# DLRM forward pass: embedding lookups, pairwise dot products, top MLP

A Trainium2 kernel in raw Bass, and a series of changes to it. Each change is traced through the code, then its result is given.

The batch of 2048 is cut into 16 tiles; most embedding rows arrive by indirect DMA, are transposed on the tensor engine in `turn` and copied into `vecs` by the scalar engine. Seven tables of 1000 rows are read instead by one-hot matmuls over high and low halves of the table, stored in `picked` and copied into `vecs` by `place_picked`. `products` forms the dot products of a tile, and for each group of tiles the pieces `rows`, `pairs`, `layer1`, `layer2` and `layer3` finish the MLP through two alternating banks of `mlp_ps`. The tensor, vector and scalar queues walk one shared list of pieces, with semaphores between them. The Trainium skill's PSUM page states that matmuls start and complete in program order, that the scalar and vector queues are strict FIFO, and that an increment attached to an engine instruction fires on its completion.

## The inputs

The reference program's inputs, by name, type and shape:

~~~text
r_dense_features: float32 [2048, 128]
ids: int32 [2048, 26]
tbl_0: float32 [1000, 128]
tbl_1: float32 [12500, 128]
tbl_2: float32 [1250, 128]
tbl_3: float32 [125000, 128]
tbl_4: float32 [1250, 128]
tbl_5: float32 [1250, 128]
tbl_6: float32 [1250, 128]
tbl_7: float32 [1000, 128]
tbl_8: float32 [1000, 128]
tbl_9: float32 [12500, 128]
tbl_10: float32 [1000, 128]
tbl_11: float32 [1250, 128]
tbl_12: float32 [1250, 128]
tbl_13: float32 [1250, 128]
tbl_14: float32 [1250, 128]
tbl_15: float32 [1000, 128]
tbl_16: float32 [1250, 128]
tbl_17: float32 [12500, 128]
tbl_18: float32 [12500, 128]
tbl_19: float32 [1250, 128]
tbl_20: float32 [1250, 128]
tbl_21: float32 [1250, 128]
tbl_22: float32 [1000, 128]
tbl_23: float32 [1000, 128]
tbl_24: float32 [1250, 128]
tbl_25: float32 [1250, 128]
W_top1: float32 [607, 512]
b_top1: float32 [512]
W_top2: float32 [512, 256]
b_top2: float32 [256]
W_top3: float32 [256, 1]
~~~

## The kernel

This version passes the check below.

~~~python
from contextlib import ExitStack
import concourse.bass as bass
from concourse import mybir
F32 = mybir.dt.float32
F32R = mybir.dt.float32r
I32 = mybir.dt.int32
ALU = mybir.AluOpType
ACT = mybir.ActivationFunctionType
P = 128
D = 128
QUAD = 32
J = P // QUAD
BANK = 512
BLOCK = 4
E_RING = 10
X_SLOTS = 2
HOT_RING = 4
GATHER_GROUP = 4
HOT_TABLES = [7, 7, 7, 7]
ONE_HOT_ROWS = 1000
ALONE = 0
GROUPS = [4, 4, 4, 2, 2]
def runs(positions):
    out = []
    for i, x in enumerate(positions):
        if out and x == out[-1][1] + out[-1][2]:
            out[-1][2] += 1
        else:
            out.append([i, x, 1])
    return out
def dlrm_kernel(nc, dense, ids, id_columns, tables, w1, b1, w2, b2, w3, out):
    B = dense.shape[0]
    TILES = B // P
    F = len(tables)
    V = F + 1
    PAIRS = V * (V - 1) // 2
    N1, N2 = w2.shape
    M1, M2 = N1 // P, N2 // P
    CH = 3
    PC = PAIRS // CH
    assert PC * CH == PAIRS and PC <= P and sum(GROUPS) == TILES and B == P * TILES
    hot = [f for f in range(F) if tables[f].shape[0] == ONE_HOT_ROWS]
    KR = 125
    KC = ONE_HOT_ROWS // KR
    NH = max(HOT_TABLES)
    BLOCKS = TILES // BLOCK
    assert len(hot) >= NH == HOT_TABLES[0] and len(HOT_TABLES) == BLOCKS
    units = [(n, i) for n in range(BLOCKS) for i in range(HOT_TABLES[n])]
    units_to = [sum(HOT_TABLES[:n]) for n in range(BLOCKS + 1)]
    UNITS = len(units)
    FIRST = units_to[1]
    members = []
    for t in range(TILES):
        arrive = [0] + [f + 1 for f in range(F) if f not in hot[:HOT_TABLES[t // BLOCK]]]
        members.append([arrive[g:g + GATHER_GROUP] for g in range(0, len(arrive), GATHER_GROUP)])
    group_at = [sum(len(m) for m in members[:t]) for t in range(TILES)]
    ring_rows = [0] * E_RING
    gathers_by = []
    for k, m in enumerate(m for tile in members for m in tile):
        ring_rows[k % E_RING] += len(m) - (0 in m)
        gathers_by.append(ring_rows[k % E_RING])
    XW = P * V
    PAD = QUAD - V
    first_pair = [g * (V - 1) - g * (g - 1) // 2 for g in range(V)]
    g_first = [sum(GROUPS[:g]) for g in range(len(GROUPS))]
    g_last = [g_first[g] + GROUPS[g] - 1 for g in range(len(GROUPS))]
    group_of = [g for g, w in enumerate(GROUPS) for _ in range(w)]
    STEPS = UNITS * KC
    def steps_before(t):
        n, k = divmod(t, BLOCK)
        here, then = units_to[min(n + 1, BLOCKS)] * KC, units_to[min(n + 2, BLOCKS)] * KC
        return here + (then - here) * k // BLOCK
    def mixed(picks, others):
        out = []
        for n, piece in enumerate(others):
            out += [piece] + picks[-(-len(picks) * n // len(others)):-(-len(picks) * (n + 1) // len(others))]
        return out if others else list(picks)
    BURSTS = 4
    TURN_AFTER = [0, 1, 1, 2, 3]
    FILLS = [range(r, min(r + J, V - 1)) for r in range(0, V - 1, J)]
    rows_of = lambda g: [("rows", g, r) for r in FILLS]
    pairs_of = lambda g: [("pairs", g, c) for c in range(CH)]
    layer1_of = lambda g: [("layer1", g, m) for m in range(M1)]
    layer2_of = lambda g: [("layer2", g, m) for m in range(M2)]
    layer3_of = lambda g: [("layer3", g, 0)]
    after = {(t, i): [] for t in range(TILES) for i in range(BURSTS)}
    before = {t: [] for t in range(TILES + 1)}
    late = {part: [] for part in ("layer1", "layer2", "layer3")}
    for g, e in enumerate(g_last[:-1]):
        after[e + 1, 0] += rows_of(g)[:4]
        after[e + 1, 1] += rows_of(g)[4:]
        after[e + 1, 2] += pairs_of(g)[:1]
        after[e + 1, 3] += pairs_of(g)[1:]
        layers = layer1_of(g) + layer2_of(g) + layer3_of(g)
        start, end = BURSTS * (e + 2), BURSTS * (g_last[g + 1] + 1) + 2
        for n, part in enumerate(layers):
            t, i = divmod(start + (end - start) * n // len(layers), BURSTS)
            if t < TILES:
                after[t, i].append(part)
            else:
                late[part[0]].append(part)
    g = len(GROUPS) - 1
    before[TILES] = (mixed(late["layer1"], rows_of(g)) + mixed(late["layer2"], pairs_of(g))
                     + mixed(late["layer3"], layer1_of(g)) + layer2_of(g) + layer3_of(g))
    def steps_after(t, i):
        s0, s1 = steps_before(t), steps_before(t + 1)
        return min(s1, s0 - (-(s1 - s0) // BURSTS) * (i + 1))
    def between(t, i):
        picks = [("pick", t, s) for s in range(steps_after(t, i - 1), steps_after(t, i))]
        turns = [("turn", t + 1, g) for g in range(len(members[t + 1])) if TURN_AFTER[g] == i
                 ] if t + 1 < TILES - ALONE else []
        return mixed(picks, mixed(after[t, i], turns))
    def at_first():
        out = []
        for s in range(steps_before(0)):
            out.append(("pick", 0, s))
            out += [("turn", 0, g) for g in range(len(members[0]))
                    if s + 1 == steps_before(0) * (4 * len(members[0]) + 6 * (g + 1)) // (10 * len(members[0]))]
        return out
    def at_start_of(t):
        return before[t] + [("turn", t, g) for g in range(len(members[t]) if TILES - ALONE <= t < TILES else 0)]
    use_at = {}
    for t in range(TILES + 1):
        for piece in before[t] + [x for i in range(BURSTS) for x in after.get((t, i), [])]:
            use_at[piece] = len(use_at)
    ctx = ExitStack()
    with ctx:
        def sb(name, shape, dt=F32):
            return ctx.enter_context(nc.sbuf_tensor(name, shape, dt))
        def sem(name):
            return ctx.enter_context(nc.semaphore(name))
        ident = sb("ident", [P, P])
        ids_sb = sb("ids_sb", [P, TILES * F], I32)
        row_of_i = sb("row_of_i", [P, KC], I32)
        row_of = sb("row_of", [P, KC])
        rows_in = sb("rows_in", [P, E_RING, GATHER_GROUP, D])
        vecs = sb("vecs", [P, X_SLOTS, XW + PAD])
        tab_hi = sb("tab_hi", [P, NH, KC, D], F32R)
        tab_lo = sb("tab_lo", [P, NH, KC, D], F32R)
        id_rows = sb("id_rows", [P, 2, BANK], I32)
        hots = sb("hots", [P, HOT_RING, BANK], F32R)
        picked = sb("picked", [P, 2, NH, BANK])
        gram = sb("gram", [P, V - 1, BLOCK, QUAD])
        pairs_row = sb("pairs_row", [P, J, PAIRS])
        pairs_col = sb("pairs_col", [P, CH, BLOCK, J, QUAD])
        dense_col = sb("dense_col", [P, 3, BLOCK, P])
        w1_dense = sb("w1_dense", [P, 2, N1])
        w1_pairs = sb("w1_pairs", [P, CH, N1])
        w2_sb = sb("w2_sb", [P, M1, N2])
        w3_sb = sb("w3_sb", [P, M2])
        b1_sb = sb("b1_sb", [P, M1])
        b2_sb = sb("b2_sb", [P, M2])
        h1 = sb("h1", [P, M1, BANK])
        h2 = sb("h2", [P, M2, BANK])
        y_sb = sb("y_sb", [P, TILES])
        flat = {"h1": h1[:, :, :].rearrange("p m n -> p (m n)"), "h2": h2[:, :, :].rearrange("p m n -> p (m n)"),
                "gram": gram[:, :, :, :].rearrange("p g k q -> p (g k q)"),
                "pairs_row": pairs_row[:, :, :].rearrange("p j n -> p (j n)")}
        rooms = [("h1", 0), ("h1", 1), ("h2", 0), ("gram", 0), ("gram", 1), ("gram", 2), ("pairs_row", 0)]
        stage = [flat[name][0:KR, n * KC * D:(n + 1) * KC * D] for name, n in rooms]
        turn_ps = ctx.enter_context(nc.psum_tensor("turn_ps", [P, BANK], F32))
        gram_ps = [ctx.enter_context(nc.psum_tensor(f"gram_ps{i}", [P, BANK], F32)) for i in range(2)]
        mlp_ps = [ctx.enter_context(nc.psum_tensor(f"mlp_ps{i}", [P, BANK], F32)) for i in range(2)]
        pick_ps = [ctx.enter_context(nc.psum_tensor(f"pick_ps{i}", [P, BANK], F32)) for i in range(2)]
        ids_ps = ctx.enter_context(nc.psum_tensor("ids_ps", [P, BANK], F32))
        ids_landed = sem("ids_landed")
        landed = [sem(f"landed{s}") for s in range(E_RING)]
        dense_landed = [sem(f"dense_landed{s}") for s in range(2)]
        table_landed = [sem(f"table_landed{i}") for i in range(NH)]
        id_rows_landed = [sem(f"id_rows_landed{s}") for s in range(2)]
        weights_landed = sem("weights_landed")
        ident_ready = sem("ident_ready")
        row_of_made = sem("row_of_made")
        row_of_ready = sem("row_of_ready")
        pads_zero = sem("pads_zero")
        w1_added = sem("w1_added")
        table_hi = sem("table_hi")
        table_lo = sem("table_lo")
        turned = sem("turned")
        turn_taken = sem("turn_taken")
        picks_placed = sem("picks_placed")
        ids_shown = sem("ids_shown")
        hot_made = sem("hot_made")
        hot_used = sem("hot_used")
        pick_taken = sem("pick_taken")
        gram_done = sem("gram_done")
        gram_taken = sem("gram_taken")
        bank_full = [sem(f"bank_full{i}") for i in range(2)]
        bank_taken = [sem(f"bank_taken{i}") for i in range(2)]
        y_stored = sem("y_stored")
        WEIGHT_LOADS = 2 + CH + 4
        block = ctx.enter_context(nc.Block())
        def wait_taken(eng, number):
            eng.wait_ge(bank_taken[number % 2], number // 2 + 1)
        def slot_vecs(t):
            return vecs[:, t % X_SLOTS, 0:XW].rearrange("p (s v) -> p s v", v=V)
        def unit_ids(u):
            n, i = units[u]
            return id_columns[hot[i]:hot[i] + 1, n * BANK:(n + 1) * BANK].to_broadcast([P, BANK])
        def units_shown(t):
            return min(UNITS, -(-min(STEPS, steps_before(t + 1) + HOT_RING) // KC))
        @block.sync
        def _(sp):
            sp.dma_start(ids_sb[:, :], ids.rearrange("(p t) f -> p (t f)", t=TILES)).then_inc(ids_landed, 16)
            def load_dense(t):
                k = group_at[t]
                if k >= E_RING:
                    sp.wait_ge(turned, k - E_RING + 1)
                sp.dma_start(rows_in[:, k % E_RING, 0, :],
                             dense.rearrange("(p t) d -> t p d", t=TILES)[t]).then_inc(dense_landed[t % 2], 16)
            def load_ids(u):
                if u >= 2 and u - 2 < FIRST:
                    sp.wait_ge(hot_made, KC * (u - 1))
                elif u >= 2:
                    sp.wait_ge(ids_shown, u - 2 - FIRST + 1)
                sp.dma_start(id_rows[:, u % 2, :], unit_ids(u)).then_inc(id_rows_landed[u % 2], 16)
            def load_table(i):
                sp.dma_start(stage[i], tables[hot[i]].rearrange("(p c) d -> p (c d)", c=KC)
                             ).then_inc(table_landed[i], 16)
            load_table(0)
            load_ids(0)
            load_ids(1)
            load_table(1)
            load_dense(0)
            for i in range(2, NH):
                load_table(i)
            load_dense(1)
            sp.dma_start(w1_dense[:, 0, :], w1[0:D, :]).then_inc(weights_landed, 16)
            sp.dma_start(w1_dense[:, 1, :], w1[D + PAIRS:2 * D + PAIRS, :]).then_inc(weights_landed, 16)
            for c in range(CH):
                sp.dma_start(w1_pairs[0:PC, c, :], w1[D + c * PC:D + (c + 1) * PC, :]).then_inc(weights_landed, 16)
            sp.dma_start(w2_sb[:, :, :], w2.rearrange("(k p) n -> p k n", p=P)).then_inc(weights_landed, 16)
            sp.dma_start(w3_sb[:, :], w3.rearrange("(k p) n -> p (k n)", p=P),
                         allow_slow_non_contiguous=True).then_inc(weights_landed, 16)
            sp.dma_start(b1_sb[:, :], b1.rearrange("(k p) -> p k", p=P),
                         allow_slow_non_contiguous=True).then_inc(weights_landed, 16)
            sp.dma_start(b2_sb[:, :], b2.rearrange("(k p) -> p k", p=P),
                         allow_slow_non_contiguous=True).then_inc(weights_landed, 16)
            for u in range(2, FIRST):
                load_ids(u)
            u = units_to[1]
            for t in range(TILES):
                while u < units_shown(t):
                    load_ids(u)
                    u += 1
                if t + 2 < TILES:
                    load_dense(t + 2)
            wait_taken(sp, use_at["layer3", len(GROUPS) - 1, 0])
            sp.dma_start(out.rearrange("(p t) n -> p (t n)", t=TILES), y_sb[:, :]).then_inc(y_stored, 16)
            sp.wait_ge(y_stored, 16)
        @block.gpsimd
        def _(pool):
            nc.gpsimd.memset(ident[:, :], 0.0).then_inc(row_of_made, 1)
            pool.wait_ge(row_of_made, 1)
            nc.gpsimd.affine_select(out=ident[:, :], in_=ident[:, :], compare_op=ALU.not_equal, fill=1.0, base=0,
                                    pattern=[[-1, P]], channel_multiplier=1).then_inc(ident_ready, 1)
            nc.gpsimd.iota(row_of_i[:, :], [[1, KC]], base=0, channel_multiplier=KC).then_inc(row_of_made, 1)
            pool.wait_ge(ids_landed, 16)
            for t in range(TILES):
                for g, group in enumerate(members[t]):
                    k = group_at[t] + g
                    if k >= E_RING:
                        pool.wait_ge(turned, k - E_RING + 1)
                    for i, pos in enumerate(group):
                        if pos == 0:
                            continue
                        f = pos - 1
                        nc.gpsimd.indirect_dma_start(
                            rows_in[:, k % E_RING, i, :], None, tables[f],
                            bass.IndirectOffsetOnAxis(ap=ids_sb[:, t * F + f:t * F + f + 1], axis=0),
                        ).then_inc(landed[k % E_RING], 16)
        @block.tensor
        def _(pe):
            def take_bank(number):
                if number >= 2:
                    wait_taken(pe, number - 2)
                return number % 2
            def turn(t, g):
                k = group_at[t] + g
                pe.wait_ge(landed[k % E_RING], 16 * gathers_by[k])
                if g == 0:
                    pe.wait_ge(dense_landed[t % 2], 16 * (t // 2 + 1))
                if k >= 1:
                    pe.wait_ge(turn_taken, k)
                for i in range(len(members[t][g])):
                    mm = nc.tensor.transpose(turn_ps[:, i * P:(i + 1) * P],
                                             rows_in[:, k % E_RING, i, :], ident[:, :])
                mm.then_inc(turned, 1)
            def pick(s):
                u, c = divmod(s, KC)
                i = units[u][1]
                if u < NH and c == 0:
                    pe.wait_ge(table_lo, i + 1)
                    pe.wait_ge(table_hi, i + 1)
                if c == 0 and u >= 2:
                    pe.wait_ge(pick_taken, u - 1)
                pe.wait_ge(hot_made, s + 1)
                nc.tensor.matmul(pick_ps[u % 2][:, :], tab_hi[0:KR, i, c, :], hots[0:KR, s % HOT_RING, :],
                                 start=(c == 0), stop=False)
                nc.tensor.matmul(pick_ps[u % 2][:, :], tab_lo[0:KR, i, c, :], hots[0:KR, s % HOT_RING, :],
                                 start=False, stop=(c == KC - 1)).then_inc(hot_used, 1)
            def products(t, i):
                flat = vecs[:, t % X_SLOTS, :]
                h, q0 = divmod(i * QUAD // BURSTS, QUAD // 2)
                if i == 0:
                    pe.wait_ge(turn_taken, group_at[t] + len(members[t]))
                    pe.wait_ge(picks_placed, t + 1)
                if t >= 1 and q0 == 0:
                    pe.wait_ge(gram_taken, 2 * (t - 1) + h + 1)
                for q in range(q0, q0 + QUAD // BURSTS):
                    for j in range(J):
                        s = QUAD * j + QUAD // 2 * h + q
                        mm = nc.tensor.matmul(gram_ps[h][QUAD * j:QUAD * (j + 1), q * V:(q + 1) * V],
                                              flat[:, s * V:s * V + QUAD], flat[:, s * V:(s + 1) * V],
                                              start=True, stop=True)
                if q == QUAD // 2 - 1:
                    mm.then_inc(gram_done, 1)
            def rows(g, fill):
                w = GROUPS[g] * QUAD
                if fill[0] == 0:
                    pe.wait_ge(gram_taken, 2 * (g_last[g] + 1))
                b = take_bank(use_at["rows", g, fill])
                for i, f in enumerate(fill):
                    mm = nc.tensor.transpose(mlp_ps[b][0:w, i * P:(i + 1) * P],
                                             gram[:, f, 0:GROUPS[g], :].rearrange("p k q -> p (k q)"), ident[:, :])
                mm.then_inc(bank_full[b], 1)
            def pairs(g, c):
                w = GROUPS[g] * QUAD
                if c == 0:
                    wait_taken(pe, use_at["rows", g, FILLS[-1]])
                b = take_bank(use_at["pairs", g, c])
                for j in range(J):
                    mm = nc.tensor.transpose(mlp_ps[b][0:PC, j * w:(j + 1) * w],
                                             pairs_row[0:w, j, c * PC:(c + 1) * PC], ident[0:w, 0:w])
                mm.then_inc(bank_full[b], 1)
            def layer1(g, m):
                n = GROUPS[g] * P
                if g == 0 and m == 0:
                    pe.wait_ge(w1_added, 1)
                    pe.wait_ge(weights_landed, 16 * WEIGHT_LOADS)
                if m == 0:
                    pe.wait_ge(turn_taken, group_at[g_last[g]] + 1)
                    wait_taken(pe, use_at["pairs", g, CH - 1])
                b = take_bank(use_at["layer1", g, m])
                nc.tensor.matmul(mlp_ps[b][:, 0:n], w1_dense[:, 0, m * P:(m + 1) * P],
                                 dense_col[:, g % 3, 0:GROUPS[g], :].rearrange("p k s -> p (k s)"),
                                 start=True, stop=False)
                for c in range(CH):
                    mm = nc.tensor.matmul(
                        mlp_ps[b][:, 0:n], w1_pairs[0:PC, c, m * P:(m + 1) * P],
                        pairs_col[0:PC, c, 0:GROUPS[g], :, :].rearrange("p k j q -> p (k j q)"),
                        start=False, stop=(c == CH - 1))
                mm.then_inc(bank_full[b], 1)
            def layer2(g, m):
                n = GROUPS[g] * P
                b = take_bank(use_at["layer2", g, m])
                for k in range(M1):
                    wait_taken(pe, use_at["layer1", g, k])
                    mm = nc.tensor.matmul(mlp_ps[b][:, 0:n], w2_sb[:, k, m * P:(m + 1) * P], h1[:, k, 0:n],
                                          start=(k == 0), stop=(k == M1 - 1))
                mm.then_inc(bank_full[b], 1)
            def layer3(g, _):
                b = take_bank(use_at["layer3", g, 0])
                for m in range(M2):
                    wait_taken(pe, use_at["layer2", g, m])
                for k in range(GROUPS[g]):
                    for m in range(M2):
                        mm = nc.tensor.matmul(mlp_ps[b][:, k:k + 1], h2[:, m, k * P:(k + 1) * P], w3_sb[:, m:m + 1],
                                              start=(m == 0), stop=(m == M2 - 1))
                mm.then_inc(bank_full[b], 1)
            share = {"pick": lambda t, s: pick(s), "turn": turn, "rows": rows, "pairs": pairs, "layer1": layer1,
                     "layer2": layer2, "layer3": layer3}
            pe.wait_ge(ident_ready, 1)
            pe.wait_ge(pads_zero, X_SLOTS)
            for name, x, y in at_first():
                share[name](x, y)
            for t in range(TILES):
                for name, x, y in at_start_of(t):
                    share[name](x, y)
                for i in range(BURSTS):
                    products(t, i)
                    for name, x, y in between(t, i):
                        share[name](x, y)
            for name, x, y in at_start_of(TILES):
                share[name](x, y)
        @block.vector
        def _(dve):
            def bank_ready(number):
                dve.wait_ge(bank_full[number % 2], number // 2 + 1)
                return number % 2
            def low_half(i):
                dve.wait_ge(table_landed[i], 16)
                dve.wait_ge(table_hi, i + 1)
                nc.vector.tensor_tensor(tab_lo[0:KR, i, :, :].rearrange("p c d -> p (c d)"), stage[i],
                                        tab_hi[0:KR, i, :, :].rearrange("p c d -> p (c d)"),
                                        ALU.subtract).then_inc(table_lo, 1)
            def hot(s):
                u, c = divmod(s, KC)
                if c == 0:
                    if u < FIRST:
                        dve.wait_ge(id_rows_landed[u % 2], 16 * (u // 2 + 1))
                    else:
                        dve.wait_ge(ids_shown, u - FIRST + 1)
                if c == HOT_RING and u + 1 < NH:
                    low_half(u + 1)
                if s >= HOT_RING:
                    dve.wait_ge(hot_used, s - HOT_RING + 1)
                nc.vector.tensor_scalar(hots[0:KR, s % HOT_RING, :], (id_rows[:, u % 2, :] if u < FIRST else ids_ps[:, :])[0:KR, :], row_of[0:KR, c:c + 1], None,
                                        ALU.is_equal).then_inc(hot_made, 1)
            def take_products(t, h):
                g = group_of[t]
                k = t - g_first[g]
                dve.wait_ge(gram_done, 2 * t + h + 1)
                nc.vector.tensor_copy(
                    gram[:, :, k, QUAD // 2 * h:QUAD // 2 * (h + 1)].rearrange("p g q -> p q g"),
                    gram_ps[h][:, 0:QUAD // 2 * V].rearrange("p (q g) -> p q g", g=V)[:, :, 0:V - 1],
                ).then_inc(gram_taken, 1)
            def rows(g, fill):
                w = GROUPS[g] * QUAD
                b = bank_ready(use_at["rows", g, fill])
                for i, f in enumerate(fill):
                    src = mlp_ps[b][0:w, i * P:(i + 1) * P].rearrange("p (j v) -> p j v", j=J)
                    op = nc.vector.tensor_copy(
                        pairs_row[0:w, :, first_pair[f]:first_pair[f] + V - 1 - f], src[:, :, f + 1:V])
                op.then_inc(bank_taken[b], 1)
            def pairs(g, c):
                w = GROUPS[g]
                b = bank_ready(use_at["pairs", g, c])
                nc.vector.tensor_copy(
                    pairs_col[0:PC, c, 0:w, :, :].rearrange("p k j q -> p j k q"),
                    mlp_ps[b][0:PC, 0:J * w * QUAD].rearrange("p (j k q) -> p j k q", j=J, q=QUAD),
                ).then_inc(bank_taken[b], 1)
            def pick(t, s):
                if s + HOT_RING < STEPS:
                    hot(s + HOT_RING)
            share = {"pick": pick, "rows": rows, "pairs": pairs}
            def do_share(pieces):
                for name, x, y in pieces:
                    if name in share:
                        share[name](x, y)
            for s in range(X_SLOTS):
                nc.vector.memset(vecs[:, s, XW:XW + PAD], 0.0).then_inc(pads_zero, 1)
            dve.wait_ge(row_of_made, 2)
            nc.vector.tensor_copy(row_of[:, :], row_of_i[:, :]).then_inc(row_of_ready, 1)
            dve.wait_ge(row_of_ready, 1)
            low_half(0)
            for s in range(HOT_RING):
                hot(s)
            do_share(at_first())
            dve.wait_ge(weights_landed, 16 * WEIGHT_LOADS)
            nc.vector.tensor_tensor(w1_dense[:, 0, :], w1_dense[:, 0, :], w1_dense[:, 1, :],
                                    ALU.add).then_inc(w1_added, 1)
            for t in range(TILES):
                do_share(at_start_of(t))
                for i in range(BURSTS):
                    do_share(between(t, i))
                    if (i + 1) % (BURSTS // 2) == 0:
                        take_products(t, i // (BURSTS // 2))
            do_share(at_start_of(TILES))
        @block.scalar
        def _(act):
            def high_half(i):
                act.wait_ge(table_landed[i], 16)
                nc.scalar.copy(tab_hi[0:KR, i, :, :].rearrange("p c d -> p (c d)"), stage[i]).then_inc(table_hi, 1)
            def show_ids(u):
                act.wait_ge(id_rows_landed[u % 2], 16 * (u // 2 + 1))
                act.wait_ge(hot_made, KC * u)
                nc.scalar.copy(ids_ps[:, :], id_rows[:, u % 2, :]).then_inc(ids_shown, 1)
            def take_pick(u):
                n, i = units[u]
                act.wait_ge(hot_used, KC * (u + 1))
                if n >= 2:
                    act.wait_ge(picks_placed, BLOCK * (n - 1))
                nc.scalar.copy(picked[:, n % 2, i, :], pick_ps[u % 2][:, :]).then_inc(pick_taken, 1)
            def pick(t, s):
                ahead = s + HOT_RING
                u, c = divmod(s, KC)
                if ahead % KC == 0 and FIRST * KC <= ahead < STEPS:
                    show_ids(ahead // KC)
                if c == KC - 1:
                    take_pick(u)
                    if u < FIRST - 1:
                        place_picked(0, range(u, u + 1))
                if c == 0 and u + 2 < NH:
                    high_half(u + 2)
            def take_turned(t, g):
                g_of, slot = group_of[t], slot_vecs(t)
                if t >= X_SLOTS and g == 0:
                    act.wait_ge(gram_done, 2 * (t - X_SLOTS + 1))
                act.wait_ge(turned, group_at[t] + g + 1)
                if g == 0:
                    nc.scalar.copy(dense_col[:, g_of % 3, t - g_first[g_of], :], turn_ps[:, 0:P])
                for i, pos, n in runs(members[t][g]):
                    op = nc.scalar.copy(slot[:, :, pos:pos + n].rearrange("p s v -> p v s"),
                                        turn_ps[:, i * P:(i + n) * P].rearrange("p (v s) -> p v s", v=n))
                op.then_inc(turn_taken, 1)
            def place_picked(t, which):
                n, k = divmod(t, BLOCK)
                if not which:
                    return
                act.wait_ge(pick_taken, units_to[n] + which[-1] + 1)
                for i, pos, m in runs([hot[i] + 1 for i in which]):
                    i += which[0]
                    op = nc.scalar.copy(slot_vecs(t)[:, :, pos:pos + m].rearrange("p s v -> p v s"),
                                        picked[:, n % 2, i:i + m, k * P:(k + 1) * P])
                if which[-1] == HOT_TABLES[n] - 1:
                    op.then_inc(picks_placed, 1)
            def bank_ready(number):
                act.wait_ge(bank_full[number % 2], number // 2 + 1)
                return number % 2
            def layer1(g, m):
                n = GROUPS[g] * P
                if g == 0 and m == 0:
                    act.wait_ge(table_lo, NH)
                    act.wait_ge(weights_landed, 16 * WEIGHT_LOADS)
                b = bank_ready(use_at["layer1", g, m])
                nc.scalar.activation(h1[:, m, 0:n], mlp_ps[b][:, 0:n], ACT.Relu,
                                     bias=b1_sb[:, m:m + 1]).then_inc(bank_taken[b], 1)
            def layer2(g, m):
                n = GROUPS[g] * P
                b = bank_ready(use_at["layer2", g, m])
                nc.scalar.activation(h2[:, m, 0:n], mlp_ps[b][:, 0:n], ACT.Relu,
                                     bias=b2_sb[:, m:m + 1]).then_inc(bank_taken[b], 1)
            def layer3(g, _):
                b = bank_ready(use_at["layer3", g, 0])
                nc.scalar.copy(y_sb[:, g_first[g]:g_first[g] + GROUPS[g]],
                               mlp_ps[b][:, 0:GROUPS[g]]).then_inc(bank_taken[b], 1)
            share = {"pick": pick, "turn": take_turned, "layer1": layer1, "layer2": layer2, "layer3": layer3}
            def do_share(pieces):
                for name, x, y in pieces:
                    if name in share:
                        share[name](x, y)
            high_half(0)
            high_half(1)
            do_share(at_first())
            place_picked(0, range(FIRST - 1, FIRST))
            for t in range(TILES):
                do_share(at_start_of(t))
                if TILES - ALONE <= t:
                    place_picked(t, range(HOT_TABLES[-1]))
                placed = 0
                for i in range(BURSTS):
                    do_share(between(t, i))
                    if i >= BURSTS - 2 and t + 1 < TILES - ALONE:
                        n, k = divmod(t + 1, BLOCK)
                        done = HOT_TABLES[n] if k else steps_after(t, i) // KC - units_to[n]
                        place_picked(t + 1, range(placed, done))
                        placed = done
            do_share(at_start_of(TILES))
def kernel(**inputs):
    import numpy as np
    import concourse.bacc as bacc
    from concourse.bass_utils import run_bass_kernel_spmd
    nc = bacc.Bacc("TRN2", target_bir_lowering=False, num_devices=1)
    arrays = {}
    def dram_in(name, a):
        a = np.ascontiguousarray(a)
        arrays[name] = a
        return nc.dram_tensor(name, a.shape, mybir.dt.from_np(a.dtype), kind="ExternalInput").ap()
    ids = np.asarray(inputs["ids"])
    B, F = ids.shape
    tiles = B // P
    dense = dram_in("dense", inputs["r_dense_features"])
    ids_ap = dram_in("ids", ids)
    id_columns = dram_in("id_columns", ids.reshape(P, tiles, F).transpose(2, 1, 0).reshape(F, B))
    tables = [dram_in(f"tbl_{f}", inputs[f"tbl_{f}"]) for f in range(F)]
    weights = [dram_in(n, inputs[n]) for n in ("W_top1", "b_top1", "W_top2", "b_top2", "W_top3")]
    out = nc.dram_tensor("y", (B, 1), F32, kind="ExternalOutput").ap()
    dlrm_kernel(nc, dense, ids_ap, id_columns, tables, *weights, out)
    r = run_bass_kernel_spmd(nc, [arrays], core_ids=[0])
    return r.results[0]["y"]
~~~

## The check

Each version is built for the chip and then run in the instruction-level simulator with its race detector on. The run must end, and the outputs must be finite and agree with the reference within bounds. A version can fail by a data race (a PSUM bank conflict among them), a semaphore race, a deadlock, NaN or inf, wrong values, a read of memory that it has not written, or a refusal by the build. The simulator fills memory that was never written with NaN and refuses most reads of bytes that still belong to an earlier tile.

## Change 1, to the kernel above

This one passes the check and is taken as given; a later change starts from it.

~~~diff
--- before.py
+++ after.py
@@ -19,7 +19,7 @@
 HOT_TABLES = [7, 7, 7, 7]
 ONE_HOT_ROWS = 1000
 ALONE = 0
-GROUPS = [4, 4, 4, 2, 2]
+GROUPS = [4, 4, 4, 4]
 def runs(positions):
     out = []
     for i, x in enumerate(positions):
@@ -70,13 +70,7 @@
         n, k = divmod(t, BLOCK)
         here, then = units_to[min(n + 1, BLOCKS)] * KC, units_to[min(n + 2, BLOCKS)] * KC
         return here + (then - here) * k // BLOCK
-    def mixed(picks, others):
-        out = []
-        for n, piece in enumerate(others):
-            out += [piece] + picks[-(-len(picks) * n // len(others)):-(-len(picks) * (n + 1) // len(others))]
-        return out if others else list(picks)
     BURSTS = 4
-    TURN_AFTER = [0, 1, 1, 2, 3]
     FILLS = [range(r, min(r + J, V - 1)) for r in range(0, V - 1, J)]
     rows_of = lambda g: [("rows", g, r) for r in FILLS]
     pairs_of = lambda g: [("pairs", g, c) for c in range(CH)]
@@ -85,30 +79,33 @@
     layer3_of = lambda g: [("layer3", g, 0)]
     after = {(t, i): [] for t in range(TILES) for i in range(BURSTS)}
     before = {t: [] for t in range(TILES + 1)}
-    late = {part: [] for part in ("layer1", "layer2", "layer3")}
-    for g, e in enumerate(g_last[:-1]):
-        after[e + 1, 0] += rows_of(g)[:4]
-        after[e + 1, 1] += rows_of(g)[4:]
-        after[e + 1, 2] += pairs_of(g)[:1]
-        after[e + 1, 3] += pairs_of(g)[1:]
-        layers = layer1_of(g) + layer2_of(g) + layer3_of(g)
-        start, end = BURSTS * (e + 2), BURSTS * (g_last[g + 1] + 1) + 2
-        for n, part in enumerate(layers):
-            t, i = divmod(start + (end - start) * n // len(layers), BURSTS)
-            if t < TILES:
-                after[t, i].append(part)
+    for g, e in enumerate(g_last):
+        left = TILES - 1 - e
+        if left >= 4:
+            after[e + 1, 0] += rows_of(g)[:4]
+            after[e + 1, 1] += rows_of(g)[4:]
+            after[e + 1, 2] += pairs_of(g)[:1]
+            after[e + 1, 3] += pairs_of(g)[1:]
+            if left > 4:
+                places = [(e + 2, 0), (e + 2, 2), (e + 3, 0), (e + 3, 2), (e + 4, 0), (e + 4, 2), (e + 5, 3)]
             else:
-                late[part[0]].append(part)
-    g = len(GROUPS) - 1
-    before[TILES] = (mixed(late["layer1"], rows_of(g)) + mixed(late["layer2"], pairs_of(g))
-                     + mixed(late["layer3"], layer1_of(g)) + layer2_of(g) + layer3_of(g))
+                places = [(e + 2, 0), (e + 2, 1), (e + 2, 2), (e + 2, 3), (e + 3, 1), (e + 3, 2), (e + 3, 3)]
+            for place, part in zip(places, layer1_of(g) + layer2_of(g) + layer3_of(g)):
+                after[place].append(part)
+        else:
+            before[e + 1] += rows_of(g) + pairs_of(g) + layer1_of(g) + layer2_of(g) + layer3_of(g)
+    def mixed(picks, others):
+        out = []
+        for n, piece in enumerate(others):
+            out += [piece] + picks[len(picks) * n // len(others):len(picks) * (n + 1) // len(others)]
+        return out if others else list(picks)
     def steps_after(t, i):
         s0, s1 = steps_before(t), steps_before(t + 1)
         return min(s1, s0 - (-(s1 - s0) // BURSTS) * (i + 1))
     def between(t, i):
         picks = [("pick", t, s) for s in range(steps_after(t, i - 1), steps_after(t, i))]
-        turns = [("turn", t + 1, g) for g in range(len(members[t + 1])) if TURN_AFTER[g] == i
-                 ] if t + 1 < TILES - ALONE else []
+        turns = [("turn", t + 1, g) for g in range(2 * i, 2 * i + 2)
+                 if t + 1 < TILES - ALONE and g < len(members[t + 1])]
         return mixed(picks, mixed(after[t, i], turns))
     def at_first():
         out = []
@@ -178,7 +175,7 @@
         table_lo = sem("table_lo")
         turned = sem("turned")
         turn_taken = sem("turn_taken")
-        picks_placed = sem("picks_placed")
+        vecs_ready = sem("vecs_ready")
         ids_shown = sem("ids_shown")
         hot_made = sem("hot_made")
         hot_used = sem("hot_used")
@@ -303,8 +300,7 @@
                 flat = vecs[:, t % X_SLOTS, :]
                 h, q0 = divmod(i * QUAD // BURSTS, QUAD // 2)
                 if i == 0:
-                    pe.wait_ge(turn_taken, group_at[t] + len(members[t]))
-                    pe.wait_ge(picks_placed, t + 1)
+                    pe.wait_ge(vecs_ready, t + 1)
                 if t >= 1 and q0 == 0:
                     pe.wait_ge(gram_taken, 2 * (t - 1) + h + 1)
                 for q in range(q0, q0 + QUAD // BURSTS):
@@ -339,11 +335,11 @@
                     pe.wait_ge(w1_added, 1)
                     pe.wait_ge(weights_landed, 16 * WEIGHT_LOADS)
                 if m == 0:
-                    pe.wait_ge(turn_taken, group_at[g_last[g]] + 1)
+                    pe.wait_ge(vecs_ready, g_last[g] + 1)
                     wait_taken(pe, use_at["pairs", g, CH - 1])
                 b = take_bank(use_at["layer1", g, m])
                 nc.tensor.matmul(mlp_ps[b][:, 0:n], w1_dense[:, 0, m * P:(m + 1) * P],
-                                 dense_col[:, g % 3, 0:GROUPS[g], :].rearrange("p k s -> p (k s)"),
+                                 dense_col[:, g % 2, 0:GROUPS[g], :].rearrange("p k s -> p (k s)"),
                                  start=True, stop=False)
                 for c in range(CH):
                     mm = nc.tensor.matmul(
@@ -470,7 +466,7 @@
                 n, i = units[u]
                 act.wait_ge(hot_used, KC * (u + 1))
                 if n >= 2:
-                    act.wait_ge(picks_placed, BLOCK * (n - 1))
+                    act.wait_ge(vecs_ready, BLOCK * (n - 1))
                 nc.scalar.copy(picked[:, n % 2, i, :], pick_ps[u % 2][:, :]).then_inc(pick_taken, 1)
             def pick(t, s):
                 ahead = s + HOT_RING
@@ -489,7 +485,7 @@
                     act.wait_ge(gram_done, 2 * (t - X_SLOTS + 1))
                 act.wait_ge(turned, group_at[t] + g + 1)
                 if g == 0:
-                    nc.scalar.copy(dense_col[:, g_of % 3, t - g_first[g_of], :], turn_ps[:, 0:P])
+                    nc.scalar.copy(dense_col[:, g_of % 2, t - g_first[g_of], :], turn_ps[:, 0:P])
                 for i, pos, n in runs(members[t][g]):
                     op = nc.scalar.copy(slot[:, :, pos:pos + n].rearrange("p s v -> p v s"),
                                         turn_ps[:, i * P:(i + n) * P].rearrange("p (v s) -> p v s", v=n))
@@ -504,7 +500,7 @@
                     op = nc.scalar.copy(slot_vecs(t)[:, :, pos:pos + m].rearrange("p s v -> p v s"),
                                         picked[:, n % 2, i:i + m, k * P:(k + 1) * P])
                 if which[-1] == HOT_TABLES[n] - 1:
-                    op.then_inc(picks_placed, 1)
+                    op.then_inc(vecs_ready, 1)
             def bank_ready(number):
                 act.wait_ge(bank_full[number % 2], number // 2 + 1)
                 return number % 2
~~~

## Change 2, on top of change 1

This one passes the check and is taken as given; some later changes start from it.

~~~diff
--- before.py
+++ after.py
@@ -140,7 +140,7 @@
         gram = sb("gram", [P, V - 1, BLOCK, QUAD])
         pairs_row = sb("pairs_row", [P, J, PAIRS])
         pairs_col = sb("pairs_col", [P, CH, BLOCK, J, QUAD])
-        dense_col = sb("dense_col", [P, 3, BLOCK, P])
+        dense_col = sb("dense_col", [P, 2, BLOCK, P])
         w1_dense = sb("w1_dense", [P, 2, N1])
         w1_pairs = sb("w1_pairs", [P, CH, N1])
         w2_sb = sb("w2_sb", [P, M1, N2])
~~~

## Change 3, on top of change 2

~~~diff
--- before.py
+++ after.py
@@ -97,7 +97,7 @@
     def mixed(picks, others):
         out = []
         for n, piece in enumerate(others):
-            out += [piece] + picks[len(picks) * n // len(others):len(picks) * (n + 1) // len(others)]
+            out += picks[len(picks) * n // len(others):len(picks) * (n + 1) // len(others)] + [piece]
         return out if others else list(picks)
     def steps_after(t, i):
         s0, s1 = steps_before(t), steps_before(t + 1)
@@ -106,7 +106,7 @@
         picks = [("pick", t, s) for s in range(steps_after(t, i - 1), steps_after(t, i))]
         turns = [("turn", t + 1, g) for g in range(2 * i, 2 * i + 2)
                  if t + 1 < TILES - ALONE and g < len(members[t + 1])]
-        return mixed(picks, mixed(after[t, i], turns))
+        return mixed(picks, turns + after[t, i])
     def at_first():
         out = []
         for s in range(steps_before(0)):
~~~

The change makes `mixed` emit each share of picks before its piece, and makes `between` list a burst's turns ahead of its `after` pieces. Two things are to be checked: whether the `after` pieces still run in the order that `use_at` numbers for `bank_full` and `bank_taken`, and whether each turn that leads to a `dense_col` slot being rewritten still follows the `layer1` matmuls that read that slot.

`use_at` numbers pieces by tile, then burst, then position in `after[t, i]`. The new list `turns + after[t, i]` keeps `after` in its own order, and `mixed` emits every entry of `others` once, in order. Its slices meet end to end from 0 to `len(picks)`. In burst (8, 3), where two picks and three pieces meet, they are 0:0, 0:1 and 1:2, and the pieces are `layer3` of group 0 and then two `pairs` of group 1, as numbered. The tensor, vector and scalar queues all call `between`, so `bank_full` and `bank_taken` are raised and awaited in one order.

A turn can now pass an `after` piece only inside its own burst. `layer1` of group 0 last reads slot 0 at (6, 2), and tile 8, which rewrites it, is turned in (7, 0). The `after` piece there is `layer2`, which reads `h1`. `layer1` of group 1 last reads slot 1 at (10, 2), and tile 12 is turned in (11, 0). A whole burst separates each pair, and the copy waits for `turned`, so both slots are read first.

Verdict: it passes the check.

Result: the version passed the check.

## Change 4, to the kernel above

~~~diff
--- before.py
+++ after.py
@@ -76,7 +76,7 @@
             out += [piece] + picks[-(-len(picks) * n // len(others)):-(-len(picks) * (n + 1) // len(others))]
         return out if others else list(picks)
     BURSTS = 4
-    TURN_AFTER = [0, 1, 1, 2, 3]
+    TURN_AFTER = [0, 1, 2, 2, 3]
     FILLS = [range(r, min(r + J, V - 1)) for r in range(0, V - 1, J)]
     rows_of = lambda g: [("rows", g, r) for r in FILLS]
     pairs_of = lambda g: [("pairs", g, c) for c in range(CH)]
~~~

The change moves the turn of the third gather group of the next tile from the second burst to the third. Two things are to be checked: whether `turn` and `take_turned` still handle groups in the order that the counts of `turned` and `turn_taken` assume, and whether the waits in `products` cover every `take_turned` and `place_picked` copy into that tile's `vecs` slot.

`between` picks the groups with `TURN_AFTER[g] == i`, scanning `g` upward. The entries 0, 1, 2, 2, 3 never fall, so the five groups of a tile come once each and in order: 0, then 1, then 2 and 3, then 4. `mixed` keeps that order, and the tensor and scalar queues walk the same list. The turn of group `k` waits for `turn_taken` at `k`, one increment per earlier group; its copy waits for `turned` at `k + 1`. Both counts match the order.

`products(t, 0)` waits for `turn_taken` at `group_at[t] + len(members[t])`, which is 5t + 5, and for `picks_placed` at t + 1. The first is raised by the last copy of group 4, now as before in burst 3. The second is raised by the copy that brings the seventh table. The two counts are separate, so it does not matter which ends first. The copies fill different columns, since `arrive` leaves out the hot tables. The wait on `gram_done` that frees the slot stands at group 0, in burst 0, ahead of every copy.

Verdict: it passes the check.

Result: the version passed the check.

## Change 5, on top of change 2

~~~diff
--- before.py
+++ after.py
@@ -19,7 +19,8 @@
 HOT_TABLES = [7, 7, 7, 7]
 ONE_HOT_ROWS = 1000
 ALONE = 0
-GROUPS = [4, 4, 4, 4]
+STEPS_IN = [19, 19, 18, 20, 12, 12, 12, 12, 11, 11, 11, 11, 0, 0, 0, 0]
+GROUPS = [3,4,4,2,2,1]
 def runs(positions):
     out = []
     for i, x in enumerate(positions):
~~~

The change sets `GROUPS` to six groups of three, four, four, two, two and one tiles, and adds a list `STEPS_IN`. Two things are to be checked: whether `layer1` and `layer2` of a group have read `pairs_col` and `h1` before the next group's pieces overwrite them, and whether `layer1` has read a `dense_col` slot before `take_turned` fills it for the group two later.

`GROUPS` gives last tiles 2, 6, 10, 12, 14 and 15. For group 2 `left` is 5: `layer1` stands at (12, 0), (12, 2), (13, 0), (13, 2), `layer2` at (14, 0), (14, 2), `layer3` at (15, 3). For group 3 `left` is 3, so its whole chain sits in `before[13]`. There its `pairs` overwrite two tiles of `pairs_col` that two `layer1` pieces of group 2 have still to read. Its `layer1` overwrites columns 0 to 255 of `h1` ahead of group 2's `layer2`. Tiles 7 and 8 are corrupted.

`dense_col` is hit earlier in the queue. Groups 2 and 4 share slot 0, and burst (12, 0) lists turn 0 and turn 1 of tile 13 before group 2's first `layer1`. Turn 1 waits for `turn_taken` at 66, so tile 13's dense column has already replaced tile 7's.

Last, `before[15]` runs `layer2` of group 4 over columns 0 to 255 of `h2`, and `layer3` of group 2 reads them at (15, 3). Tiles 7 and 8 receive the outputs of tiles 13 and 14.

Verdict: it gives wrong values.

Result: the version gave wrong values.

~~~text
output 0 (2048, 1): relative error 4.589e-01 (under 2e-2 is asked for); farthest at (1864, 0): -0.58293217420578 for 0.48486846685409546
~~~
